# A change to a kernel

A Trainium2 kernel in Tile for eight cores. Each change is traced through the code before it is run; then its result is given, and at the end why.

## The inputs

From the reference program:

~~~python
kernel_name = 'mk_xattn_ffn_d1_seqx_r4_a95ef8'
~~~

The reference program's inputs, by name, type and shape, before any split over the cores:

~~~text
x: bfloat16 [8, 256, 512]
ctx_512: bfloat16 [8, 256, 128]
L0_ffn_gate_w: bfloat16 [512, 8]
L0_ffn_w_gate: bfloat16 [8, 512, 352]
L0_ffn_w_up: bfloat16 [8, 512, 352]
L0_ffn_w_down: bfloat16 [8, 352, 512]
L0_ffn_sw_gate: bfloat16 [512, 704]
L0_ffn_sw_up: bfloat16 [512, 704]
L0_ffn_sw_down: bfloat16 [704, 512]
~~~

## The kernel

This version passes the check below.

~~~python
import concourse.bass as bass
import concourse.tile as tile
from concourse import mybir
from concourse.masks import make_identity
from concourse.libnrt import PhysicalAddress
from concourse.replica_groups import get_dma_mask_from_physical, logical_to_physical_core_id
ACT = mybir.ActivationFunctionType
ALU = mybir.AluOpType
BF = mybir.dt.bfloat16
F32 = mybir.dt.float32
I32 = mybir.dt.int32
MESH = ("core_a", "core_b", "hbm")
def input_shard_spec():
    return {"x": (MESH, None, None), "ctx_512": (MESH, None, None)}
def route_to(arm, rank):
    first = arm.logical - arm.logical % 8
    phys = logical_to_physical_core_id(first + rank, arm.node_id_4)
    pa = PhysicalAddress.from_phys(phys)
    return pa.pnc, arm.pa.rid, get_dma_mask_from_physical(arm.pa.phys, phys)
def kernel(tc, ins, outs):
    nc = tc.nc
    x, ctx, out = ins["x"], ins["ctx_512"], outs[0]
    with (
        tc.sbuf_pool(name="wts", bufs=1) as wp,
        tc.sbuf_pool(name="const", bufs=1) as cp,
        tc.sbuf_pool(name="work", bufs=2) as sp,
        tc.sbuf_pool(name="hid", bufs=3) as hp,
        tc.psum_pool(name="ps_sc", bufs=2) as ps_sc,
        tc.psum_pool(name="ps_1", bufs=1) as ps_1,
        tc.psum_pool(name="ps_m", bufs=2) as ps_m,
    ):
        x_sb = cp.tile([128, 2, 512], BF, name="x_sb")
        nc.sync.dma_start(x_sb[:, 0, :], x[0, 0:128, :])
        ctx_sb = cp.tile([128, 2, 128], BF, name="ctx_sb")
        nc.scalar.dma_start(ctx_sb[:], ctx[0].rearrange("(n p) c -> p n c", p=128))
        nc.sync.dma_start(x_sb[:, 1, :], x[0, 128:256, :])
        gw = wp.tile([128, 4, 8], BF, name="gw")
        nc.scalar.dma_start(gw[:], ins["L0_ffn_gate_w"].rearrange("(k p) e -> p k e", p=128))
        wg_s = wp.tile([128, 4, 704], BF, name="wg_s")
        wu_s = wp.tile([128, 4, 704], BF, name="wu_s")
        wd_s = wp.tile([128, 6, 512], BF, name="wd_s")
        nc.sync.dma_start(wg_s[:], ins["L0_ffn_sw_gate"].rearrange("(k p) h -> p k h", p=128))
        nc.sync.dma_start(wu_s[:], ins["L0_ffn_sw_up"].rearrange("(k p) h -> p k h", p=128))
        nc.sync.dma_start(wd_s[:, 0:5, :], ins["L0_ffn_sw_down"][0:640, :].rearrange("(t p) d -> p t d", p=128))
        nc.sync.dma_start(wd_s[0:64, 5, :], ins["L0_ffn_sw_down"][640:704, :])
        wdn = ins["L0_ffn_w_down"].rearrange("e h d -> (e h) d")
        wg_r = wp.tile([128, 4, 2816], BF, name="wg_r")
        wu_r = wp.tile([128, 4, 2816], BF, name="wu_r")
        wd_r = wp.tile([128, 22, 512], BF, name="wd_r")
        for e in range(8):
            nc.sync.dma_start(wg_r[:, :, e * 352 : (e + 1) * 352], ins["L0_ffn_w_gate"][e].rearrange("(k p) h -> p k h", p=128))
            nc.sync.dma_start(wu_r[:, :, e * 352 : (e + 1) * 352], ins["L0_ffn_w_up"][e].rearrange("(k p) h -> p k h", p=128))
            a, b = (352 * e) // 128, (352 * (e + 1)) // 128
            nc.sync.dma_start(wd_r[:, a:b, :], wdn[a * 128 : b * 128, :].rearrange("(t p) d -> p t d", p=128))
        E_T = mybir.EngineType
        with tc.manual_schedule(engines={E_T.PE, E_T.Activation, E_T.DVE, E_T.Pool}):
            _body(tc, nc, out, x_sb, ctx_sb, gw, wg_s, wu_s, wd_s, wg_r, wu_r, wd_r, cp, sp, hp, ps_sc, ps_1, ps_m)
K2_MAX = 192.0
def _body(tc, nc, out, x_sb, ctx_sb, gw, wg_s, wu_s, wd_s, wg_r, wu_r, wd_r, cp, sp, hp, ps_sc, ps_1, ps_m):
    E_T = mybir.EngineType
    jm = cp.tile([128, 128], I32, name="jm")
    nc.gpsimd.iota(jm[:], pattern=[[1, 128]], base=0, channel_multiplier=-1)
    pidx = cp.tile([128, 1], I32, name="pidx")
    nc.gpsimd.iota(pidx[:], pattern=[[0, 1]], base=0, channel_multiplier=1)
    vaug = cp.tile([128, 2, 8, 17], BF, name="vaug")
    nc.gpsimd.memset(vaug[:], 1.0)
    mhalf = cp.tile([128, 1], F32, name="mhalf")
    nc.vector.memset(mhalf[:], -0.5)
    ones = cp.tile([128, 1], BF, name="ones")
    nc.vector.memset(ones[:], 1.0)
    ident = cp.tile([128, 128], BF, name="ident")
    nc.vector.tensor_scalar(ident[:], jm[:], 0, None, ALU.is_equal)
    podd = cp.tile([128, 1], I32, name="podd")
    nc.vector.tensor_scalar(podd[:], pidx[:], 4, 1, ALU.logical_shift_right, ALU.bitwise_and)
    msk = cp.tile([128, 2], F32, name="msk")
    nc.vector.tensor_copy(msk[:, 1:2], podd[:])
    nc.vector.tensor_scalar(msk[:, 0:1], msk[:, 1:2], -1.0, 1.0, ALU.mult, ALU.add)
    sq = cp.tile([128, 16, 16], F32, name="sq")
    nc.scalar.activation(sq[:].rearrange("p h d -> p (h d)"), ctx_sb[:].rearrange("p n c -> p (n c)"), ACT.Square)
    kT_ps = ps_m.tile([128, 2, 128], BF, name="kT_ps", tag="m")
    for tt in range(2):
        nc.tensor.transpose(kT_ps[:, tt, :], ctx_sb[:, tt, :], ident[:])
    kT = cp.tile([128, 2, 256], BF, name="kT")
    for p in range(2):
        nc.scalar.activation(kT[:, p, :], kT_ps[:].rearrange("p a b -> p (a b)"), ACT.Copy, scale=msk[:, p : p + 1])
    qs, qT = [None, None], [None, None]
    n_st = {}
    def stats(st):
        st6 = sp.tile([128, 6], F32, name="st6")
        nc.vector.bn_stats(st6[:], x_sb[:, st, :])
        mv = sp.tile([128, 2], F32, name="mv")
        nc.vector.bn_aggr(mv[:], st6[:])
        n_st[st] = (mv, rstd_of(mv))
    def rstd_of(mv):
        ve = sp.tile([128, 1], F32, name="ve")
        nc.vector.tensor_scalar(ve[:], mv[:, 1:2], 1e-5, None, ALU.add)
        rs = sp.tile([128, 1], F32, name="rs")
        nc.gpsimd.tensor_tensor(rs[:], ve[:], mhalf[:], ALU.pow)
        return rs
    def queries(st, before_evac=None):
        mv, rs = n_st[st]
        q = cp.tile([128, 4, 8, 16], BF, name=f"q{st}")
        nc.vector.tensor_scalar(
            q[:].rearrange("p g j d -> p j g d"), x_sb[:, st, :].rearrange("p (j g d) -> p j g d", j=8, g=4), mv[:, 0:1], rs[:], ALU.subtract, ALU.mult
        )
        qT_ps = ps_m.tile([128, 4, 128], BF, name="qT_ps", tag="m")
        for g in range(4):
            nc.tensor.transpose(qT_ps[:, g, :], q[:, g].rearrange("p j d -> p (j d)"), ident[:])
        if before_evac is not None:
            before_evac()
        t = cp.tile([128, 2, 512], BF, name=f"qT{st}")
        nc.vector.tensor_copy(t[:, 0, :], qT_ps[:].rearrange("p g s -> p (g s)"))
        nc.vector.tensor_copy(t[:, 1, :], t[:, 0, :])
        qs[st], qT[st] = q, t
    flag = cp.tile([1, 1], I32, name="flag")
    regs = []
    def check_keys():
        k2 = sp.tile([128, 16], F32, name="k2")
        nc.vector.reduce_sum(k2[:], sq[:], axis=mybir.AxisListType.X)
        big = sp.tile([128, 16], BF, name="big")
        nc.vector.tensor_scalar(big[:], k2[:], K2_MAX, None, ALU.is_le)
        big1 = sp.tile([128, 1], BF, name="big1")
        nc.vector.tensor_reduce(big1[:], big[:], axis=mybir.AxisListType.X, op=ALU.min)
        cnt = ps_1.tile([1, 1], F32, name="cnt", tag="y")
        nc.tensor.matmul(cnt[:], lhsT=big1[:], rhs=ones[:], start=True, stop=True)
        nc.scalar.activation(flag[:], cnt[:], ACT.Copy)
    def load_flag():
        regs.append(nc.values_load(flag[0:1, 0:1], engines=[E_T.PE, E_T.DVE], min_val=0, max_val=128))
    def shift_scores(st):
        with tc.If(regs[0] < 128, preferred_fallthrough_block=False):
            q, t = qs[st], qT[st]
            km = sp.tile([128, 2, 256], BF, name="km")
            on = sp.tile([128, 2], F32, name="on")
            oi = sp.tile([128, 1], I32, name="oi")
            for p in range(2):
                nc.vector.tensor_scalar(km[:, p, :], kT[:, p, :], msk[:, p : p + 1], None, ALU.mult)
                nc.vector.tensor_scalar(oi[:], pidx[:], 30, None, ALU.bitwise_and)
                nc.vector.tensor_scalar(on[:, p : p + 1], oi[:], 16 * (1 - p), None, ALU.is_equal)
                nc.vector.tensor_scalar(kT[:, p, :], km[:, p, :], on[:, p : p + 1], None, ALU.add)
            mx = sp.tile([128, 4, 4, 2], F32, name="mx")
            for r in range(4):
                for p in range(2):
                    sc = ps_sc.tile([128, 4, 256], F32, name="sc_t", tag="sc")
                    for g in range(4):
                        nc.tensor.matmul(
                            sc[:, g, :],
                            lhsT=t[32 * r : 32 * r + 32, 0, g * 128 : g * 128 + 128],
                            rhs=km[32 * r : 32 * r + 32, p, :],
                            start=True, stop=True, tile_position=(32 * r, 0),
                        )
                    nc.vector.reduce_max(mx[:, :, r, p : p + 1].rearrange("p g o -> p (g o)"), sc[:], axis=mybir.AxisListType.X)
            q2 = sp.tile([128, 4, 4, 2, 16], BF, name="q2")
            neg = sp.tile([128, 4, 4, 2], F32, name="neg")
            hi = sp.tile([128, 4, 4, 2], BF, name="hi")
            lo = sp.tile([128, 4, 4, 2], BF, name="lo")
            nc.vector.tensor_scalar(neg[:], mx[:], -1.0, None, ALU.mult)
            nc.vector.tensor_copy(hi[:], neg[:])
            nc.vector.tensor_tensor(lo[:], neg[:], hi[:], ALU.subtract)
            for p in range(2):
                nc.vector.tensor_copy(q2[:].rearrange("p g r q d -> p (g r q d)"), q[:].rearrange("p g j d -> p (g j d)"))
                nc.vector.tensor_copy(q2[:, :, :, 1 - p, 0], hi[:, :, :, p])
                nc.vector.tensor_copy(q2[:, :, :, 1 - p, 1], lo[:, :, :, p])
                qT2 = ps_m.tile([128, 4, 128], BF, name="qT2", tag="m")
                for g in range(4):
                    nc.tensor.transpose(qT2[:, g, :], q2[:, g].rearrange("p r q d -> p (r q d)"), ident[:])
                nc.vector.tensor_copy(t[:, p, :], qT2[:].rearrange("p g s -> p (g s)"))
    Es, x1s, s6s, xTs, cbs, mvs = {}, {}, {}, {}, {}, {}
    CH = [(rr, p, tt) for rr in range(2) for p in range(2) for tt in range(2)]
    def att_init(st):
        Es[st] = cp.tile([128, 2, 8, 4, 128], BF, name=f"E{st}")
        x1s[st] = cp.tile([128, 512], F32, name=f"x1_{st}")
        s6s[st] = cp.tile([128, 2, 6], F32, name=f"st6b{st}")
    def score_mm(st, c, r2, dst):
        rr, p, tt = CH[c]
        r = rr * 2 + r2
        nc.tensor.matmul(
            dst, lhsT=kT[32 * r : 32 * r + 32, p, tt * 128 : tt * 128 + 128], rhs=qT[st][32 * r : 32 * r + 32, p, :],
            start=True, stop=True, tile_position=(32 * r, 0),
        )
    def chunk(st, c):
        rr, p, tt = CH[c]
        Ev = Es[st][:].rearrange("p n (r q) g s -> p n r q (g s)", q=2)
        sc = ps_sc.tile([128, 2, 512], F32, name="sc", tag="sc")
        for r2 in range(2):
            score_mm(st, c, r2, sc[:, r2, :])
        nc.scalar.activation(Ev[:, tt, rr * 2 : rr * 2 + 2, p, :], sc[:], ACT.Exp, scale=0.25)
    def half_chunk(st, c, r2):
        rr, p, tt = CH[c]
        Ev = Es[st][:].rearrange("p n (r q) g s -> p n r q (g s)", q=2)
        sc = ps_1.tile([128, 512], F32, name="sch", tag="sch")
        score_mm(st, c, r2, sc[:])
        nc.scalar.activation(Ev[:, tt, rr * 2 + r2, p, :], sc[:], ACT.Exp, scale=0.25)
    pvs = {}
    def pv_mm(st, rr, p):
        if p == 0:
            pvs[st] = ps_m.tile([128, 16, 17], F32, name="pv", tag="m")
        pv = pvs[st]
        for j in (4 * rr + p, 4 * rr + 2 + p):
            for g in range(4):
                for tt in range(2):
                    nc.tensor.matmul(pv[:, (j % 4) * 4 + g, :], lhsT=Es[st][:, tt, j, g, :], rhs=vaug[:, tt, j, :], start=tt == 0, stop=tt == 1)
    def att_out(st, rr):
        pv = pvs[st]
        rec = sp.tile([128, 16, 1], F32, name="rec")
        nc.vector.reciprocal(rec[:], pv[:, :, 16:17])
        h = slice(rr * 256, rr * 256 + 256)
        at = sp.tile([128, 16, 16], F32, name="at")
        nc.vector.tensor_tensor(at[:], pv[:, :, 0:16], rec[:].broadcast_to([128, 16, 16]), ALU.mult)
        nc.vector.tensor_tensor(x1s[st][:, h], at[:].rearrange("p h d -> p (h d)"), x_sb[:, st, h], ALU.add)
        nc.vector.bn_stats(s6s[st][:, rr, :], x1s[st][:, h])
    def ln2(st):
        mv = sp.tile([128, 2], F32, name="mvb")
        nc.vector.bn_aggr(mv[:], s6s[st][:])
        mvs[st] = (mv, rstd_of(mv))
    def xt(st):
        mv, rs = mvs[st]
        xn = sp.tile([128, 512], BF, name="xn")
        xT_ps = ps_m.tile([128, 4, 128], BF, name="xT_ps", tag="m")
        xT = cp.tile([128, 4, 128], BF, name=f"xT{st}")
        for rr in range(2):
            h = slice(rr * 256, rr * 256 + 256)
            nc.vector.tensor_scalar(xn[:, h], x1s[st][:, h], mv[:, 0:1], rs[:], ALU.subtract, ALU.mult)
            for k in (2 * rr, 2 * rr + 1):
                nc.tensor.transpose(xT_ps[:, k, :], xn[:, k * 128 : (k + 1) * 128], ident[:])
        nc.vector.tensor_copy(xT[:], xT_ps[:])
        xTs[st] = xT
    combs = {}
    def route(st):
        xT = xTs[st]
        lg = ps_m.tile([128, 8], F32, name="lg", tag="m")
        for k in range(4):
            nc.tensor.matmul(lg[:], lhsT=xT[:, k, :], rhs=gw[:, k, :], start=k == 0, stop=k == 3)
        lgs = sp.tile([128, 8], F32, name="lgs")
        nc.vector.tensor_copy(lgs[:], lg[:])
        top = sp.tile([128, 8], F32, name="top")
        nc.vector.max(top[:], lgs[:])
        sh = sp.tile([128, 8], F32, name="sh")
        nc.vector.tensor_scalar(sh[:], lgs[:], top[:, 0:1], None, ALU.subtract)
        ex = sp.tile([128, 8], F32, name="ex")
        sm = sp.tile([128, 1], F32, name="sm")
        nc.scalar.activation(ex[:], sh[:], ACT.Exp, accum_out=sm[:])
        mk = sp.tile([128, 8], F32, name="mk")
        nc.vector.tensor_scalar(mk[:], lgs[:], top[:, 1:2], 0.5, ALU.is_ge, ALU.mult)
        rc = sp.tile([128, 1], F32, name="rc")
        nc.vector.reciprocal(rc[:], sm[:])
        comb = sp.tile([128, 8], BF, name="comb")
        nc.vector.scalar_tensor_tensor(comb[:], ex[:], rc[:], mk[:], ALU.mult, ALU.mult)
        combs[st] = comb
    def spread(st):
        comb = combs[st]
        cb = cp.tile([128, 8, 128], BF, name=f"cb{st}")
        for hf in range(2):
            cb_ps = ps_m.tile([128, 4, 128], F32, name="cb_ps", tag="m")
            for e in range(4):
                nc.tensor.matmul(cb_ps[:, e, :], lhsT=comb[:, hf * 4 + e : hf * 4 + e + 1].broadcast_to([128, 128]), rhs=ident[:], start=True, stop=True)
            nc.scalar.activation(cb[:, hf * 4 : hf * 4 + 4, :], cb_ps[:], ACT.Copy)
        cbs[st] = cb
    every = cp.tile([128, 8, 2, 512], BF, name="every")
    mine = cp.tile([128, 2, 512], BF, name="mine")
    size = lambda t: 64 if t == ("s", 5) else 128
    S_T, R_T = [("s", i) for i in range(6)], [("r", i) for i in range(22)]
    class Group:
        def __init__(self, st, tiles):
            self.st, self.tiles = st, tiles
        def up(self):
            st, grp, n = self.st, self.tiles, len(self.tiles)
            self.gu = gu = ps_sc.tile([128, 2, 4, 128], F32, name="gu", tag="sc")
            for w, (ws, wr) in enumerate(((wg_s, wg_r), (wu_s, wu_r))):
                for i, t in enumerate(grp):
                    src, m = (ws if t[0] == "s" else wr), size(t)
                    for k in range(4):
                        nc.tensor.matmul(gu[0:m, w, i, :], lhsT=src[:, k, t[1] * 128 : t[1] * 128 + m], rhs=xTs[st][:, k, :], start=k == 0, stop=k == 3)
        def act(self):
            st, grp, gu = self.st, self.tiles, self.gu
            th = hp.tile([128, 4, 128], F32, name="th")
            s1 = hp.tile([128, 4, 128], BF, name="s1")
            s2 = hp.tile([128, 4, 128], BF, name="s2")
            if st == 0:
                hh = hp.tile([128, 4, 128], BF, name="hh", bufs=4)
            else:
                hh = hp.tile([128, 4, 128], BF, name="hh1", bufs=9)
            self.hh = hh
            segs = []
            for i, t in enumerate(grp):
                key = (size(t), t[0])
                if segs and segs[-1][2] == key:
                    segs[-1][1] = i + 1
                else:
                    segs.append([i, i + 1, key])
            for a, b, (m, kind) in segs:
                nc.scalar.activation(th[0:m, a:b, :], gu[0:m, 0, a:b, :], ACT.Tanh, scale=0.5)
                nc.vector.scalar_tensor_tensor(s1[0:m, a:b, :], th[0:m, a:b, :], 1.0, gu[0:m, 0, a:b, :], ALU.add, ALU.mult)
                if kind == "s":
                    nc.vector.scalar_tensor_tensor(hh[0:m, a:b, :], s1[0:m, a:b, :], 0.5, gu[0:m, 1, a:b, :], ALU.mult, ALU.mult)
                else:
                    nc.vector.tensor_tensor(s2[0:m, a:b, :], s1[0:m, a:b, :], gu[0:m, 1, a:b, :], ALU.mult)
            rects = []
            for i, t in enumerate(grp):
                p0 = 0 if t[0] == "r" else 128
                while p0 < 128:
                    e = (t[1] * 128 + p0) // 352
                    p1 = min(128, (e + 1) * 352 - t[1] * 128, 64 if p0 == 32 else 128)
                    if rects and rects[-1][2:] == [0, 128, e] and (p0, p1) == (0, 128):
                        rects[-1][1] = i + 1
                    else:
                        rects.append([i, i + 1, p0, p1, e])
                    p0 = p1
            for a, b, p0, p1, e in rects:
                nc.vector.tensor_tensor(
                    hh[p0:p1, a:b, :], s2[p0:p1, a:b, :], cbs[st][p0:p1, e : e + 1, :].broadcast_to([p1 - p0, b - a, 128]), ALU.mult
                )
        def down(self, y, h, first, last):
            for i, t in enumerate(self.tiles):
                m = size(t)
                nc.tensor.matmul(
                    y, lhsT=self.hh[0:m, i, :], rhs=(wd_s if t[0] == "s" else wd_r)[0:m, t[1], h],
                    start=first and i == 0, stop=last and i == len(self.tiles) - 1,
                )
    def send(cc, n, st, h):
        for arm in tc.SwitchCoreId([E_T.Pool, E_T.SP]):
            rank = arm.logical % 8
            pid, rid, mask = route_to(arm, 0)
            cc.remote_dma(every[:, rank, st, h], mine[:, st, h], remote_sem=cc.sems[n], pid=pid, routing_id=rid, dma_engine_mask=mask)
            if rank == 0:
                first = arm.logical
                total = sum(
                    bin(get_dma_mask_from_physical(logical_to_physical_core_id(first + r, arm.node_id_4), arm.pa.phys)).count("1")
                    for r in range(8)
                )
                cc.wait_inc(cc.sems[n], total, acquire=[every[:, :, st, h]])
                w = h.stop - h.start
                nb = 4 if w == 512 else 8
                for b in range(0, 8, nb):
                    nc.sync.dma_start(
                        out[b : b + nb, st * 128 : st * 128 + 128, h].rearrange("b p d -> p b d"), every[:, b : b + nb, st, h]
                    )
    stats(0)
    check_keys()
    queries(0, load_flag)
    nc.gpsimd.tensor_copy(vaug[:, :, :, 0:16], ctx_sb[:].rearrange("p n (j d) -> p n j d", d=16))
    shift_scores(0)
    att_init(0)
    att_init(1)
    chunk(0, 0)
    chunk(0, 1)
    stats(1)
    chunk(0, 2)
    queries(1)
    shift_scores(1)
    chunk(0, 3)
    pv_mm(0, 0, 0)
    chunk(0, 4)
    chunk(0, 5)
    pv_mm(0, 0, 1)
    att_out(0, 0)
    chunk(0, 6)
    chunk(0, 7)
    pv_mm(0, 1, 0)
    chunk(1, 0)
    chunk(1, 1)
    pv_mm(0, 1, 1)
    att_out(0, 1)
    ln2(0)
    chunk(1, 2)
    chunk(1, 3)
    pv_mm(1, 0, 0)
    xt(0)
    pv_mm(1, 0, 1)
    g0 = [Group(0, (S_T + R_T)[i : i + 4]) for i in range(0, 28, 4)]
    t1 = R_T + S_T
    cuts = [0, 4, 8, 12, 16, 20, 24, 26, 28]
    g1 = [Group(1, t1[a:b]) for a, b in zip(cuts, cuts[1:])]
    ALL = slice(0, 512)
    with tc.collective(replica_groups=[list(range(8))], shared_outs=[every[:]], sems=3) as cc:
        y0 = ps_1.tile([128, 512], F32, name="y0", tag="y")
        def down0(i):
            g0[i].down(y0[:], ALL, i == 0, i == 6)
        g0[0].up()
        route(0)
        att_out(1, 0)
        g0[0].act()
        half_chunk(1, 4, 0)
        spread(0)
        g0[1].up()
        half_chunk(1, 4, 1)
        g0[1].act()
        down0(0)
        half_chunk(1, 5, 0)
        g0[2].up()
        half_chunk(1, 5, 1)
        g0[2].act()
        pv_mm(1, 1, 0)
        down0(1)
        half_chunk(1, 6, 0)
        g0[3].up()
        half_chunk(1, 6, 1)
        g0[3].act()
        half_chunk(1, 7, 0)
        down0(2)
        half_chunk(1, 7, 1)
        g0[4].up()
        pv_mm(1, 1, 1)
        att_out(1, 1)
        ln2(1)
        g0[4].act()
        down0(3)
        xt(1)
        g0[5].up()
        route(1)
        g0[5].act()
        down0(4)
        spread(1)
        g0[6].up()
        g0[6].act()
        down0(5)
        g1[0].up()
        g1[0].act()
        g1[1].up()
        down0(6)
        nc.vector.tensor_tensor(mine[:, 0, :], y0[:], x1s[0][:], ALU.add)
        g1[1].act()
        send(cc, 0, 0, ALL)
        A, B = slice(0, 256), slice(256, 512)
        ya = ps_1.tile([128, 512], F32, name="ya", tag="y")
        yb = ps_1.tile([128, 512], F32, name="yb", tag="sch")
        n = len(g1)
        def downa(i):
            g1[i].down(ya[:, 0:256], A, i == 0, i == n - 1)
        def downb(i):
            g1[i].down(yb[:, 0:256], B, i == 0, i == n - 1)
        for i in range(2, n):
            g1[i].up()
            g1[i].act()
            downa(i - 2)
        downa(n - 2)
        for i in range(0, 4):
            downb(i)
        downa(n - 1)
        nc.vector.tensor_tensor(mine[:, 1, A], ya[:, 0:256], x1s[1][:, A], ALU.add)
        send(cc, 1, 1, A)
        for i in range(4, n):
            downb(i)
        nc.vector.tensor_tensor(mine[:, 1, B], yb[:, 0:256], x1s[1][:, B], ALU.add)
        send(cc, 2, 1, B)
~~~

## The check

Each version is built for the chip and then run in the instruction-level simulator with its race detector on. The run must end, and the outputs must be finite and agree with the reference within bounds. A version can fail by a data race, a semaphore race, a deadlock, NaN or inf, wrong values, a read of memory that it has not written, or a refusal by the build. The simulator fills memory that was never written with NaN and refuses most reads of bytes that still belong to an earlier tile. Tile gives a tile its slot at its first write; tiles of one tag take their slots in the order in which the code first writes them, while other ready work may be reordered; a deadlock over slots is found when the kernel is built. The race detector takes semaphore waits and drains, with what follows from them, as order. Queue order serves between TensorE's matmuls and transposes, except in the row-tile case below; on another engine it does not order a compute instruction's write after an earlier compute instruction's read, whatever the distance. It also counts as data races, when nothing orders them, two engines on one PSUM bank and 32-partition quadrant, reads included; two matmuls from different row tiles of one tiling mode into one bank and quadrant; and two Pool instructions in which different Q7 cores both read or both write the same 16 partitions, the cores being counted from each operand's start partition. A wait on an engine's compute instruction covers its earlier compute instructions. Most reads of SBUF or PSUM bytes last written under another tensor's name are refused, padding included.

## Change 1, to the kernel above

~~~diff
--- before.py
+++ after.py
@@ -27,7 +27,7 @@
         tc.sbuf_pool(name="hid", bufs=3) as hp,
         tc.psum_pool(name="ps_sc", bufs=2) as ps_sc,
         tc.psum_pool(name="ps_1", bufs=1) as ps_1,
-        tc.psum_pool(name="ps_m", bufs=2) as ps_m,
+        tc.psum_pool(name="ps_m", bufs=1) as ps_m,
     ):
         x_sb = cp.tile([128, 2, 512], BF, name="x_sb")
         nc.sync.dma_start(x_sb[:, 0, :], x[0, 0:128, :])
@@ -35,7 +35,7 @@
         nc.scalar.dma_start(ctx_sb[:], ctx[0].rearrange("(n p) c -> p n c", p=128))
         nc.sync.dma_start(x_sb[:, 1, :], x[0, 128:256, :])
         gw = wp.tile([128, 4, 8], BF, name="gw")
-        nc.scalar.dma_start(gw[:], ins["L0_ffn_gate_w"].rearrange("(k p) e -> p k e", p=128))
+        nc.sync.dma_start(gw[:], ins["L0_ffn_gate_w"].rearrange("(k p) e -> p k e", p=128))
         wg_s = wp.tile([128, 4, 704], BF, name="wg_s")
         wu_s = wp.tile([128, 4, 704], BF, name="wu_s")
         wd_s = wp.tile([128, 6, 512], BF, name="wd_s")
@@ -66,6 +66,8 @@
     nc.gpsimd.memset(vaug[:], 1.0)
     mhalf = cp.tile([128, 1], F32, name="mhalf")
     nc.vector.memset(mhalf[:], -0.5)
+    junk = cp.tile([128, 512], BF, name="junk")
+    nc.vector.memset(junk[:], 0.0)
     ones = cp.tile([128, 1], BF, name="ones")
     nc.vector.memset(ones[:], 1.0)
     ident = cp.tile([128, 128], BF, name="ident")
@@ -75,60 +77,66 @@
     msk = cp.tile([128, 2], F32, name="msk")
     nc.vector.tensor_copy(msk[:, 1:2], podd[:])
     nc.vector.tensor_scalar(msk[:, 0:1], msk[:, 1:2], -1.0, 1.0, ALU.mult, ALU.add)
+    def warm(n):
+        w = ps_1.tile([128, 512], F32, name="warm", tag="y")
+        for _ in range(n):
+            nc.tensor.matmul(w[:], lhsT=ident[:], rhs=junk[:], start=True, stop=True)
+    warm(5)
     sq = cp.tile([128, 16, 16], F32, name="sq")
     nc.scalar.activation(sq[:].rearrange("p h d -> p (h d)"), ctx_sb[:].rearrange("p n c -> p (n c)"), ACT.Square)
-    kT_ps = ps_m.tile([128, 2, 128], BF, name="kT_ps", tag="m")
+    kT_ps = ps_1.tile([128, 2, 128], BF, name="kT_ps", tag="sch")
     for tt in range(2):
         nc.tensor.transpose(kT_ps[:, tt, :], ctx_sb[:, tt, :], ident[:])
     kT = cp.tile([128, 2, 256], BF, name="kT")
     for p in range(2):
         nc.scalar.activation(kT[:, p, :], kT_ps[:].rearrange("p a b -> p (a b)"), ACT.Copy, scale=msk[:, p : p + 1])
-    qs, qT = [None, None], [None, None]
+    qs, qT = {}, {}
     n_st = {}
+    def rstd_of(mv):
+        rs = sp.tile([128, 1], F32, name="rs")
+        ve = sp.tile([128, 1], F32, name="ve")
+        nc.vector.tensor_scalar(ve[:], mv[:, 1:2], 1e-5, None, ALU.add)
+        nc.gpsimd.tensor_tensor(rs[:], ve[:], mhalf[:], ALU.pow)
+        return rs
     def stats(st):
         st6 = sp.tile([128, 6], F32, name="st6")
         nc.vector.bn_stats(st6[:], x_sb[:, st, :])
         mv = sp.tile([128, 2], F32, name="mv")
         nc.vector.bn_aggr(mv[:], st6[:])
         n_st[st] = (mv, rstd_of(mv))
-    def rstd_of(mv):
-        ve = sp.tile([128, 1], F32, name="ve")
-        nc.vector.tensor_scalar(ve[:], mv[:, 1:2], 1e-5, None, ALU.add)
-        rs = sp.tile([128, 1], F32, name="rs")
-        nc.gpsimd.tensor_tensor(rs[:], ve[:], mhalf[:], ALU.pow)
-        return rs
-    def queries(st, before_evac=None):
+    def queries(st):
         mv, rs = n_st[st]
-        q = cp.tile([128, 4, 8, 16], BF, name=f"q{st}")
+        q = cp.tile([128, 2, 4, 8, 16], BF, name=f"q{st}")
         nc.vector.tensor_scalar(
-            q[:].rearrange("p g j d -> p j g d"), x_sb[:, st, :].rearrange("p (j g d) -> p j g d", j=8, g=4), mv[:, 0:1], rs[:], ALU.subtract, ALU.mult
+            q[:, 0].rearrange("p g j d -> p j g d"), x_sb[:, st, :].rearrange("p (j g d) -> p j g d", j=8, g=4), mv[:, 0:1], rs[:], ALU.subtract, ALU.mult
         )
-        qT_ps = ps_m.tile([128, 4, 128], BF, name="qT_ps", tag="m")
+        nc.vector.tensor_copy(q[:, 1].rearrange("p g j d -> p (g j d)"), q[:, 0].rearrange("p g j d -> p (g j d)"))
+        qs[st] = q
+    def queries_t(st, p):
+        if p == 0:
+            qT[st] = cp.tile([128, 2, 512], BF, name=f"qT{st}")
+        qT_ps = ps_1.tile([128, 4, 128], BF, name="qT_ps", tag="y")
         for g in range(4):
-            nc.tensor.transpose(qT_ps[:, g, :], q[:, g].rearrange("p j d -> p (j d)"), ident[:])
-        if before_evac is not None:
-            before_evac()
-        t = cp.tile([128, 2, 512], BF, name=f"qT{st}")
-        nc.vector.tensor_copy(t[:, 0, :], qT_ps[:].rearrange("p g s -> p (g s)"))
-        nc.vector.tensor_copy(t[:, 1, :], t[:, 0, :])
-        qs[st], qT[st] = q, t
-    flag = cp.tile([1, 1], I32, name="flag")
+            nc.tensor.transpose(qT_ps[:, g, :], qs[st][:, p, g].rearrange("p j d -> p (j d)"), ident[:])
+        nc.vector.tensor_copy(qT[st][:, p, :], qT_ps[:].rearrange("p g s -> p (g s)"))
+    flag = cp.tile([1, 16], F32, name="flag")
+    flag1 = cp.tile([1, 1], I32, name="flag1")
     regs = []
     def check_keys():
         k2 = sp.tile([128, 16], F32, name="k2")
         nc.vector.reduce_sum(k2[:], sq[:], axis=mybir.AxisListType.X)
-        big = sp.tile([128, 16], BF, name="big")
-        nc.vector.tensor_scalar(big[:], k2[:], K2_MAX, None, ALU.is_le)
-        big1 = sp.tile([128, 1], BF, name="big1")
-        nc.vector.tensor_reduce(big1[:], big[:], axis=mybir.AxisListType.X, op=ALU.min)
-        cnt = ps_1.tile([1, 1], F32, name="cnt", tag="y")
-        nc.tensor.matmul(cnt[:], lhsT=big1[:], rhs=ones[:], start=True, stop=True)
-        nc.scalar.activation(flag[:], cnt[:], ACT.Copy)
+        ok = sp.tile([128, 16], BF, name="ok")
+        nc.vector.tensor_scalar(ok[:], k2[:], K2_MAX, None, ALU.is_le)
+        ok1 = sp.tile([128, 1], BF, name="ok1")
+        nc.vector.tensor_reduce(ok1[:], ok[:], axis=mybir.AxisListType.X, op=ALU.min)
+        cnt = ps_1.tile([1, 1], F32, name="cnt", tag="sch")
+        nc.tensor.matmul(cnt[:], lhsT=ok1[:], rhs=ones[:], start=True, stop=True)
+        nc.scalar.activation(flag1[:], cnt[:], ACT.Copy)
     def load_flag():
-        regs.append(nc.values_load(flag[0:1, 0:1], engines=[E_T.PE, E_T.DVE], min_val=0, max_val=128))
+        regs.append(nc.values_load(flag1[0:1, 0:1], engines=[E_T.PE, E_T.DVE], min_val=0, max_val=128))
     def shift_scores(st):
         with tc.If(regs[0] < 128, preferred_fallthrough_block=False):
-            q, t = qs[st], qT[st]
+            q = qs[st]
             km = sp.tile([128, 2, 256], BF, name="km")
             on = sp.tile([128, 2], F32, name="on")
             oi = sp.tile([128, 1], I32, name="oi")
@@ -137,39 +145,35 @@
                 nc.vector.tensor_scalar(oi[:], pidx[:], 30, None, ALU.bitwise_and)
                 nc.vector.tensor_scalar(on[:, p : p + 1], oi[:], 16 * (1 - p), None, ALU.is_equal)
                 nc.vector.tensor_scalar(kT[:, p, :], km[:, p, :], on[:, p : p + 1], None, ALU.add)
-            mx = sp.tile([128, 4, 4, 2], F32, name="mx")
+            raw_ps = ps_1.tile([128, 4, 128], BF, name="raw_ps", tag="y")
+            for g in range(4):
+                nc.tensor.transpose(raw_ps[:, g, :], q[:, 0, g].rearrange("p j d -> p (j d)"), ident[:])
+            raw = sp.tile([128, 512], BF, name="raw")
+            nc.vector.tensor_copy(raw[:], raw_ps[:].rearrange("p g s -> p (g s)"))
+            neg = sp.tile([128, 4, 4, 2], F32, name="neg")
             for r in range(4):
                 for p in range(2):
                     sc = ps_sc.tile([128, 4, 256], F32, name="sc_t", tag="sc")
                     for g in range(4):
                         nc.tensor.matmul(
                             sc[:, g, :],
-                            lhsT=t[32 * r : 32 * r + 32, 0, g * 128 : g * 128 + 128],
+                            lhsT=raw[32 * r : 32 * r + 32, g * 128 : g * 128 + 128],
                             rhs=km[32 * r : 32 * r + 32, p, :],
                             start=True, stop=True, tile_position=(32 * r, 0),
                         )
-                    nc.vector.reduce_max(mx[:, :, r, p : p + 1].rearrange("p g o -> p (g o)"), sc[:], axis=mybir.AxisListType.X)
-            q2 = sp.tile([128, 4, 4, 2, 16], BF, name="q2")
-            neg = sp.tile([128, 4, 4, 2], F32, name="neg")
+                    nc.vector.reduce_max(neg[:, :, r, p : p + 1].rearrange("p g o -> p (g o)"), sc[:], axis=mybir.AxisListType.X, negate=True)
             hi = sp.tile([128, 4, 4, 2], BF, name="hi")
-            lo = sp.tile([128, 4, 4, 2], BF, name="lo")
-            nc.vector.tensor_scalar(neg[:], mx[:], -1.0, None, ALU.mult)
             nc.vector.tensor_copy(hi[:], neg[:])
-            nc.vector.tensor_tensor(lo[:], neg[:], hi[:], ALU.subtract)
             for p in range(2):
-                nc.vector.tensor_copy(q2[:].rearrange("p g r q d -> p (g r q d)"), q[:].rearrange("p g j d -> p (g j d)"))
-                nc.vector.tensor_copy(q2[:, :, :, 1 - p, 0], hi[:, :, :, p])
-                nc.vector.tensor_copy(q2[:, :, :, 1 - p, 1], lo[:, :, :, p])
-                qT2 = ps_m.tile([128, 4, 128], BF, name="qT2", tag="m")
-                for g in range(4):
-                    nc.tensor.transpose(qT2[:, g, :], q2[:, g].rearrange("p r q d -> p (r q d)"), ident[:])
-                nc.vector.tensor_copy(t[:, p, :], qT2[:].rearrange("p g s -> p (g s)"))
+                q5 = q[:, p].rearrange("p g (r q) d -> p g r q d", q=2)
+                nc.vector.tensor_copy(q5[:, :, :, 1 - p, 0], hi[:, :, :, p])
+                nc.vector.tensor_tensor(q5[:, :, :, 1 - p, 1], neg[:, :, :, p], hi[:, :, :, p], ALU.subtract)
     Es, x1s, s6s, xTs, cbs, mvs = {}, {}, {}, {}, {}, {}
     CH = [(rr, p, tt) for rr in range(2) for p in range(2) for tt in range(2)]
     def att_init(st):
         Es[st] = cp.tile([128, 2, 8, 4, 128], BF, name=f"E{st}")
         x1s[st] = cp.tile([128, 512], F32, name=f"x1_{st}")
-        s6s[st] = cp.tile([128, 2, 6], F32, name=f"st6b{st}")
+        s6s[st] = cp.tile([128, 4, 6], F32, name=f"st6b{st}")
     def score_mm(st, c, r2, dst):
         rr, p, tt = CH[c]
         r = rr * 2 + r2
@@ -177,19 +181,16 @@
             dst, lhsT=kT[32 * r : 32 * r + 32, p, tt * 128 : tt * 128 + 128], rhs=qT[st][32 * r : 32 * r + 32, p, :],
             start=True, stop=True, tile_position=(32 * r, 0),
         )
-    def chunk(st, c):
+    def chunk(st, c, alone=False):
         rr, p, tt = CH[c]
         Ev = Es[st][:].rearrange("p n (r q) g s -> p n r q (g s)", q=2)
-        sc = ps_sc.tile([128, 2, 512], F32, name="sc", tag="sc")
+        if alone:
+            sc = ps_1.tile([128, 2, 512], F32, name="sch", tag="sch")
+        else:
+            sc = ps_sc.tile([128, 2, 512], F32, name="sc", tag="sc")
         for r2 in range(2):
             score_mm(st, c, r2, sc[:, r2, :])
         nc.scalar.activation(Ev[:, tt, rr * 2 : rr * 2 + 2, p, :], sc[:], ACT.Exp, scale=0.25)
-    def half_chunk(st, c, r2):
-        rr, p, tt = CH[c]
-        Ev = Es[st][:].rearrange("p n (r q) g s -> p n r q (g s)", q=2)
-        sc = ps_1.tile([128, 512], F32, name="sch", tag="sch")
-        score_mm(st, c, r2, sc[:])
-        nc.scalar.activation(Ev[:, tt, rr * 2 + r2, p, :], sc[:], ACT.Exp, scale=0.25)
     pvs = {}
     def pv_mm(st, rr, p):
         if p == 0:
@@ -199,15 +200,16 @@
             for g in range(4):
                 for tt in range(2):
                     nc.tensor.matmul(pv[:, (j % 4) * 4 + g, :], lhsT=Es[st][:, tt, j, g, :], rhs=vaug[:, tt, j, :], start=tt == 0, stop=tt == 1)
-    def att_out(st, rr):
-        pv = pvs[st]
-        rec = sp.tile([128, 16, 1], F32, name="rec")
-        nc.vector.reciprocal(rec[:], pv[:, :, 16:17])
-        h = slice(rr * 256, rr * 256 + 256)
-        at = sp.tile([128, 16, 16], F32, name="at")
-        nc.vector.tensor_tensor(at[:], pv[:, :, 0:16], rec[:].broadcast_to([128, 16, 16]), ALU.mult)
-        nc.vector.tensor_tensor(x1s[st][:, h], at[:].rearrange("p h d -> p (h d)"), x_sb[:, st, h], ALU.add)
-        nc.vector.bn_stats(s6s[st][:, rr, :], x1s[st][:, h])
+    def att_out(st, rr, p):
+        pv = pvs[st][:].rearrange("s (r q g) d -> s r q g d", r=2, q=2)[:, :, p]
+        rec = sp.tile([128, 2, 4, 1], F32, name="rec")
+        nc.vector.reciprocal(rec[:], pv[:, :, :, 16:17])
+        at = sp.tile([128, 2, 4, 16], F32, name="at")
+        nc.vector.tensor_tensor(at[:], pv[:, :, :, 0:16], rec[:].broadcast_to([128, 2, 4, 16]), ALU.mult)
+        half = lambda t: t.rearrange("s (r q c) -> s r q c", r=4, q=2)[:, 2 * rr : 2 * rr + 2, p, :]
+        x1v = half(x1s[st][:])
+        nc.vector.tensor_tensor(x1v, at[:].rearrange("s r g d -> s r (g d)"), half(x_sb[:, st, :]), ALU.add)
+        nc.vector.bn_stats(s6s[st][:, rr * 2 + p, :], x1v)
     def ln2(st):
         mv = sp.tile([128, 2], F32, name="mvb")
         nc.vector.bn_aggr(mv[:], s6s[st][:])
@@ -222,7 +224,8 @@
             nc.vector.tensor_scalar(xn[:, h], x1s[st][:, h], mv[:, 0:1], rs[:], ALU.subtract, ALU.mult)
             for k in (2 * rr, 2 * rr + 1):
                 nc.tensor.transpose(xT_ps[:, k, :], xn[:, k * 128 : (k + 1) * 128], ident[:])
-        nc.vector.tensor_copy(xT[:], xT_ps[:])
+        for rr in range(2):
+            nc.vector.tensor_copy(xT[:, 2 * rr : 2 * rr + 2, :], xT_ps[:, 2 * rr : 2 * rr + 2, :])
         xTs[st] = xT
     combs = {}
     def route(st):
@@ -336,36 +339,46 @@
                     )
     stats(0)
     check_keys()
-    queries(0, load_flag)
+    queries(0)
+    load_flag()
+    warm(2)
+    shift_scores(0)
+    queries_t(0, 0)
     nc.gpsimd.tensor_copy(vaug[:, :, :, 0:16], ctx_sb[:].rearrange("p n (j d) -> p n j d", d=16))
-    shift_scores(0)
     att_init(0)
     att_init(1)
     chunk(0, 0)
     chunk(0, 1)
+    queries_t(0, 1)
     stats(1)
     chunk(0, 2)
+    chunk(0, 3)
     queries(1)
+    pv_mm(0, 0, 0)
+    att_out(0, 0, 0)
+    chunk(0, 4)
     shift_scores(1)
-    chunk(0, 3)
-    pv_mm(0, 0, 0)
-    chunk(0, 4)
     chunk(0, 5)
     pv_mm(0, 0, 1)
-    att_out(0, 0)
+    att_out(0, 0, 1)
     chunk(0, 6)
     chunk(0, 7)
     pv_mm(0, 1, 0)
+    att_out(0, 1, 0)
+    queries_t(1, 0)
     chunk(1, 0)
+    warm(2)
     chunk(1, 1)
     pv_mm(0, 1, 1)
-    att_out(0, 1)
+    att_out(0, 1, 1)
     ln2(0)
+    queries_t(1, 1)
     chunk(1, 2)
+    warm(3)
     chunk(1, 3)
-    pv_mm(1, 0, 0)
+    warm(3)
     xt(0)
-    pv_mm(1, 0, 1)
+    chunk(1, 4, True)
     g0 = [Group(0, (S_T + R_T)[i : i + 4]) for i in range(0, 28, 4)]
     t1 = R_T + S_T
     cuts = [0, 4, 8, 12, 16, 20, 24, 26, 28]
@@ -375,50 +388,49 @@
         y0 = ps_1.tile([128, 512], F32, name="y0", tag="y")
         def down0(i):
             g0[i].down(y0[:], ALL, i == 0, i == 6)
+        route(0)
         g0[0].up()
-        route(0)
-        att_out(1, 0)
         g0[0].act()
-        half_chunk(1, 4, 0)
+        pv_mm(1, 0, 0)
+        att_out(1, 0, 0)
+        pv_mm(1, 0, 1)
+        att_out(1, 0, 1)
+        chunk(1, 5, True)
         spread(0)
         g0[1].up()
-        half_chunk(1, 4, 1)
         g0[1].act()
+        chunk(1, 6, True)
+        g0[2].up()
+        g0[2].act()
+        chunk(1, 7, True)
         down0(0)
-        half_chunk(1, 5, 0)
-        g0[2].up()
-        half_chunk(1, 5, 1)
-        g0[2].act()
         pv_mm(1, 1, 0)
+        att_out(1, 1, 0)
+        g0[3].up()
+        g0[3].act()
         down0(1)
-        half_chunk(1, 6, 0)
-        g0[3].up()
-        half_chunk(1, 6, 1)
-        g0[3].act()
-        half_chunk(1, 7, 0)
+        pv_mm(1, 1, 1)
+        att_out(1, 1, 1)
+        ln2(1)
+        g0[4].up()
+        g0[4].act()
         down0(2)
-        half_chunk(1, 7, 1)
-        g0[4].up()
-        pv_mm(1, 1, 1)
-        att_out(1, 1)
-        ln2(1)
-        g0[4].act()
-        down0(3)
         xt(1)
         g0[5].up()
+        g0[5].act()
+        down0(3)
         route(1)
-        g0[5].act()
+        g0[6].up()
+        g0[6].act()
         down0(4)
         spread(1)
-        g0[6].up()
-        g0[6].act()
-        down0(5)
         g1[0].up()
         g1[0].act()
+        down0(5)
         g1[1].up()
+        g1[1].act()
         down0(6)
         nc.vector.tensor_tensor(mine[:, 0, :], y0[:], x1s[0][:], ALU.add)
-        g1[1].act()
         send(cc, 0, 0, ALL)
         A, B = slice(0, 256), slice(256, 512)
         ya = ps_1.tile([128, 512], F32, name="ya", tag="y")
~~~

### Trace

1. The diff, hunk by hunk.
- `ps_m` goes from two buffers to one (tag "m").
- The `gw` load moves to the sync queue.
- New `junk` [128, 512] BF is zeroed. New `warm(n)` writes a [128, 512] F32 tile in tag "y".
- `kT_ps` moves to tag "sch".
- `queries` now fills `q` [128, 2, 4, 8, 16]. `queries_t(st, p)` transposes half `p` through tag "y".
- `flag` is declared [1, 16]; `flag1` [1, 1] I32 is the value loaded. `cnt` moves to "sch".
- `shift_scores` uses `raw_ps` (tag "y"), `raw` and `negate=True`, and patches `q` in place.
- `s6s` becomes [128, 4, 6]. `chunk(..., alone=True)` puts a two-bank tile in "sch"; `half_chunk` goes.
- `att_out` works per (rr, p). `xt` evacuates in two copies.
- The call order is rewritten, before and inside the collective.

2. PSUM space. "sc" is [128, 2, 512] F32, 4096 bytes, two banks times two buffers: 4. "y" is 2048 bytes: 1. "sch" grows to 4096 bytes: 2. "m" has one buffer, its widest tile 2048 bytes: 1. The total is 8, exactly the eight banks the Trainium skill gives. The build has room.

3. Does one "m" buffer make a cycle? The engines run in written order.
- pv(0, rr=0) lives from `pv_mm(0, 0, 0)` to `att_out(0, 0, 1)`. Between them come chunks 4 and 5 and `shift_scores(1)`, using "sc" and "y" only.
- pv(0, rr=1) lives until `att_out(0, 1, 1)`; between come `queries_t(1, 0)` and `warm(2)` on "y".
- Then `xT_ps` (copied in `xt(0)`), `lg` (copied to `lgs`), pv(1, 0) until `att_out(1, 0, 1)`, two `cb_ps`, and pv(1, 1) from `pv_mm(1, 1, 0)` to `att_out(1, 1, 1)`, with only `g0[3]` and `down0(1)` between.
- Last come `xt(1)`, `route(1)`, `spread(1)`.
Every tile's last reader is written before the next tile's first writer, so no wait points forward.

4. Tag "y": warm(5), warm(2), `raw_ps` in the If, `qT_ps` for (0, 0) and (0, 1), `raw_ps`, (1, 0), warm(2), (1, 1), warm(3), warm(3), then `y0` at `down0(0)`, then `ya`. Could a warm land inside `y0`'s accumulation? The final warm precedes `xt(0)`, and `y0` is first written after `chunk(1, 7, True)`. A warm tile has no reader; its writers are TensorE, and successive writes there are in queue order, with no row tiles. `junk` and `ident` are both written by VectorE before warm(5) is issued. Closed.

5. Tag "sch": `kT_ps` is read by two ScalarE copies; `cnt` by the `flag1` activation; chunks (1, 4) to (1, 7) by their Exp; `yb` last. In a lone chunk c=4 has rr=1, so row tiles r=2 and r=3 write `sc[:, 0, :]` and `sc[:, 1, :]`, separate banks. The next lone chunk waits for the Exp, and puts the same row tiles in the same banks. No row-tile conflict.

6. Are scores read before they exist? Chunks 0 and 1 have p=0 and follow `queries_t(0, 0)`; chunk 2 (p=1) follows `queries_t(0, 1)`. For st=1, chunks 0 and 1 follow `queries_t(1, 0)` and chunk 2 follows `queries_t(1, 1)`. `pv_mm(1, 1, 0)` takes j=4, 6, filled by chunks 4 and 5; `pv_mm(1, 1, 1)` takes j=5, 7 from chunks 6 and 7. `pv_mm(0, 0, 0)` needs j=0, 2 from chunks 0 and 1. All are written first. The `vaug` copy precedes the first `pv_mm`.

7. Does `att_out` index the right heads? `pv_mm` writes row `(j % 4) * 4 + g`, j%4 being p or 2+p. The view `(r q g)` with r=2, q=2 and `[:, :, p]` selects 8r+4p+g: the same rows. For rr=1, p=0: j=4, 6, columns 256-319 and 384-447. `half` gives r in 2:4, q=0, c=64: columns 256 and 384 onward. They match. Unwritten q=1 rows are not read.

8. `att_out(..., 0)` reads `pv` on VectorE while `pv_mm(..., 1)` writes that bank on TensorE. Is that a collision? It is one tensor, and Tile orders two engines on one bank within it. The p=1 `start` clears only written bits, not data, as the Trainium skill states for `first_mm`; each two-step group closes before the next begins.

9. Statistics: `bn_stats` takes `x1v`, [128, 2, 64] strided, into six values. Four records of 128 elements each feed `bn_aggr` over [128, 4, 6]; counts are equal, so mean and variance are those of 512. The Trainium skill does not say whether `bn_stats` takes a two-dimensional free pattern. An operand encodes several free dims generally, so nothing printed contradicts it, but it is the new operand form with least support.

10. The key flag. `flag1` is written by ScalarE before `load_flag` reads it. `flag` is never written, so it takes no slot and nobody reads it. The If body uses only PE and DVE, both loaded. `raw` is copied from `q[:, 0]` before `q5` is patched; neg, hi and lo land on slots 1-p at d=0 and 1 as before. kT times msk repeats harmlessly in `shift_scores(1)`. `negate=True` is a builder option the printed lines cannot confirm.

11. Groups. `spread(0)` precedes `g0[1]`, the first with routed tiles; `spread(1)` precedes `g1[0]`. "hh" has four slots: acts 0, 1, 2, then down 0, act 3, down 1, act 4, down 2; at most three or four are live. "hh1" has nine for eight groups. Each "sc" `gu` is consumed by its act before a third is needed.

12. Rotation in "work": `rs` and `mv` from `stats(1)` are read in `queries(1)` before `ln2(0)` and `ln2(1)` reuse slots. SBUF growth is about 3 KiB against a freed `q2`. The sends, semaphores and totals are untouched; `mine[:, 0, :]` is still added after `down0(6)`.

13. Weighing: no certain fault was met. The riskiest access is VectorE's early read of half of `pv` beside later writes to that bank, closed by the same-tensor bank ordering; the leftover doubts are the builder's view of the strided `bn_stats` and `negate`. The forecast is a pass.

Verdict before the run: it passes the check (chance of passing: 83 in 100).

### Result

The version passed the check.

## Why change 1 passed

A near version deadlocked:

~~~text
concourse.bass_interp.DeadlockException: Deadlock detected!
Tile raw_ps_389 (needed by I-377, BassTileConditionalBlock from kernel.py::138) is waiting for a slot of tag 'm' of pool 'ps_m' (bufs=1); all of that tag's slots are held by pv_350.
If the tiles on a line above must be live at the same time, raise bufs= for their tag or give some of them another tag.
Core 0, ins I-452, InstMatmult from kernel.py::180 deadlocked waiting for instruction I-384, InstTensorScalarPtr from kernel.py::147 to complete in instruction I-452
Core 0, ins I-452, InstMatmult from kernel.py::180 deadlocked waiting for instruction I-440, InstMatmult from kernel.py::158 to start in instruction I-452
[cut]
~~~

From that version to this one:

~~~diff
--- before.py
+++ after.py
@@ -116,5 +116,5 @@
         if p == 0:
             qT[st] = cp.tile([128, 2, 512], BF, name=f"qT{st}")
-        qT_ps = ps_m.tile([128, 4, 128], BF, name="qT_ps", tag="m")
+        qT_ps = ps_1.tile([128, 4, 128], BF, name="qT_ps", tag="y")
         for g in range(4):
             nc.tensor.transpose(qT_ps[:, g, :], qs[st][:, p, g].rearrange("p j d -> p (j d)"), ident[:])
@@ -146,5 +146,5 @@
                 nc.vector.tensor_scalar(on[:, p : p + 1], oi[:], 16 * (1 - p), None, ALU.is_equal)
                 nc.vector.tensor_scalar(kT[:, p, :], km[:, p, :], on[:, p : p + 1], None, ALU.add)
-            raw_ps = ps_m.tile([128, 4, 128], BF, name="raw_ps", tag="m")
+            raw_ps = ps_1.tile([128, 4, 128], BF, name="raw_ps", tag="y")
             for g in range(4):
                 nc.tensor.transpose(raw_ps[:, g, :], q[:, 0, g].rearrange("p j d -> p (j d)"), ident[:])
~~~

The place that could most easily have broken is the single slot of tag "m", now that `ps_m` has `bufs=1`. `pv_mm(0, 0, 0)` puts `pv` in that slot, and `att_out(0, 0, 1)`, written after `shift_scores(1)`, is its last reader. Anything in between that needs tag "m" must wait for a release that stands later in the manual order.

The near version put `raw_ps` there: `ps_m.tile(..., tag="m")`. Its message says that `raw_ps_389`, needed by the conditional block, waits for a slot of tag 'm' while "all of that tag's slots are held by pv_350". The block comes before the reads that would free `pv`, so the order closes a cycle.

In the passing version `raw_ps = ps_1.tile([128, 4, 128], BF, name="raw_ps", tag="y")` takes another slot. At `shift_scores(1)` the earlier "y" tile is `qT_ps` of `queries_t(0, 1)`, copied out before the block. `qT_ps` moved for the same reason: `queries_t(1, 0)` stands between `pv_mm(0, 1, 0)` and `att_out(0, 1, 1)`, where `pv` again holds "m".

The deciding rule comes from the message and the check's slot rule: a tag's slot is free only after its holder's last access, here `pv`'s last reader. Tag "y" stays clear because `y0` is first written at `down0(0)`, after the last `warm` and `qT_ps`.

The trace in hindsight. Step 3 decided it, naming `shift_scores(1)` between `pv`'s first write and last read as using "sc" and "y" only; step 4 completed it for "y".

Step 11's "at most three or four are live" is loose rather than false: the count is three at most. hh0 to hh2 are live until `down0(0)`; act 3 follows, and each later act follows another down.

Step 12's "about 3 KiB against a freed `q2`" is loose. `junk` adds 1 KiB, the two larger `q` tiles 2 KiB; `raw` adds 2 KiB over two buffers, and `q2` frees 2 KiB. It also leaves out `at`, which frees 1 KiB over its two buffers, and the dropped `mx` and `lo`, so the net is nearer 1.7 KiB. The step is also wrong that `ln2` reuses the slots of `mv`: `ln2` names its tile "mvb", and of the two only `rs` is shared.

Steps 9 and 10 left the strided `bn_stats` and `negate=True` open; the pass settles `bn_stats` for the build and simulator, not for the chip. `negate=True` stands inside the If on the key flag, and nothing printed shows that this branch was taken, so the pass settles it for the build only.

To carry over. When a change cuts a pool to `bufs=1` under a manual schedule, list for each tile of the tag its first write and last access, read or write, in call order, including tiles inside an If block (a tile written before the If and used inside it is held to the block's end), and check that no other tile of that tag is first written between them.
